# A change to a kernel

A Trainium2 kernel in raw Bass. Each change is traced through the code before it is run; then its result is given, and at the end why.

## The inputs

From the reference program:

~~~python
kernel_name = 'mk_xattn_ffn_d1_seqx_r2_69ca5d'
~~~

The reference program's inputs, by name, type and shape:

~~~text
x: float32 [1, 4096, 512]
ctx_768: float32 [1, 3202, 384]
mask_BxS_bf1: bool [1, 4096]
mask_BxS2_bf1: bool [1, 3202]
L0_xattn_Wq: float32 [512, 128]
L0_xattn_Wk: float32 [384, 128]
L0_xattn_Wv: float32 [384, 512]
L0_xattn_W_film_in: float32 [512, 1024]
L0_xattn_b_film_in: float32 [1024]
L0_xattn_W_film_out: float32 [512, 1024]
L0_xattn_b_film_out: float32 [1024]
L0_xattn_g_norm_in: float32 [512]
L0_xattn_b_norm_in: float32 [512]
L0_xattn_g_norm_out: float32 [512]
L0_xattn_b_norm_out: float32 [512]
L0_xattn_g_ffn: float32 [512]
L0_xattn_b_ffn: float32 [512]
L0_xattn_W1: float32 [512, 2048]
L0_xattn_b1: float32 [2048]
L0_xattn_W2: float32 [2048, 512]
L0_xattn_b2: float32 [512]
L0_xattn_log_dt: float32 [512]
L0_xattn_A_re: float32 [512, 64]
L0_xattn_A_im: float32 [512, 64]
L0_xattn_C_re: float32 [512, 64]
L0_xattn_C_im: float32 [512, 64]
L0_xattn_D_skip: float32 [512]
L0_xattn_mod_gate: float32 []
L0_ffn_w1: float32 [2048, 512]
L0_ffn_conv_w: float32 [2048, 1, 3]
L0_ffn_conv_b: float32 [2048]
L0_ffn_w2: float32 [512, 2048]
~~~

## The kernel

This version passes the check below. Parts that the changes do not touch are left out, as marked.

~~~python
import math
from contextlib import ExitStack
import numpy as np
import concourse.bass as bass
from concourse import mybir
F32 = mybir.dt.float32
BF16 = mybir.dt.bfloat16
F32R = mybir.dt.float32r
I32 = mybir.dt.int32
U8 = mybir.dt.uint8
ALU = mybir.AluOpType
ACT = mybir.ActivationFunctionType
AX = mybir.AxisListType
P = 128
T, D = 4096, 512
G, DV = 3202, 384
# ... lines 17 to 21 left out
TILES = T // P
# ... lines 23 to 25 left out
VC = DV // P
# ... lines 27 to 35 left out
BANK = 512
SCORE_CHUNKS = -(-G // BANK)
ROUND = 1.5 * 2 ** 23
def phase_scope(nc):
    scope = ExitStack()
    def sb(name, shape, dt=F32):
        return scope.enter_context(nc.sbuf_tensor(name, shape, dt))
    def ps(name, shape, dt=F32):
        return scope.enter_context(nc.psum_tensor(name, shape, dt))
# ... lines 45 to 48 left out
def after(m, b):
    return (m + 1, 0) if b else (m, 1)
def key_rows(h):
    at = h % 2 * 2 * DH
    return slice(at, at + DH), slice(at + DH, at + 2 * DH), slice(h * DH, (h + 1) * DH)
def prepare(nc, sem, const, a, KT, mean, dram, wide_rows):
    scope, sb, ps = phase_scope(nc)
# ... lines 56 to 65 left out
    with scope:
# ... lines 67 to 77 left out
        film = sb("film_prep", [P, VC, BANK])
        gate = sb("gate_prep", [P, 1])
        fb = sb("fb_prep", [P, 2, 8])
# ... lines 81 to 95 left out
        W = sb("W_prep", [P, LEVELS + 1, 2, PAIRS])
# ... lines 97 to 115 left out
        with nc.Block() as block:
            @block.sync
            def _(sp):
# ... lines 119 to 132 left out
                def load_ring(q):
                    if q >= 2:
                        sp.wait_ge(s["mp_done"], uses_to(q - 2))
                    if q in FILMS:
                        side, half = divmod(q // 2, 2)
# ... lines 138 to 144 left out
                def store_product(q):
                    sp.wait_ge(s["mp_read"], uses_to(q))
                    if q in FILMS:
                        side, half = divmod(q // 2, 2)
                        sp.dma_start(dram["wf_" + SIDES[side]][:, :, half * D:(half + 1) * D], film[:]).then_inc(s["film_stored"], 16)
                    else:
                        k = q // 2
                        sp.dma_start(dram["b1"][k * BANK:(k + 1) * BANK].unsqueeze(0), row[:, k % 2]).then_inc(s[f"row_stored{k % 2}"], 16)
                for j, name in enumerate(("A_re", "A_im", "C_re", "C_im")):
                    sp.dma_start(sc[:, j], a[name + "_pairs"]).then_inc(s["small_in"], 16)
                for e in range(2):
                    sp.dma_start(sc[NS * e:NS * (e + 1), 4], a["log_dt_pairs"][e, :].partition_broadcast(NS)).then_inc(s["small_in"], 16)
# ... lines 157 to 159 left out
                sp.dma_start(gate[:], a["mod_gate"].partition_broadcast(P)).then_inc(s["film_rows_in"], 16)
                for k, side in enumerate(SIDES):
                    sp.dma_start(fb[:, k], a["b_film_" + side].rearrange("(p e) -> p e", e=8)).then_inc(s["film_rows_in"], 16)
# ... lines 163 to 182 left out
                sp.wait_ge(s["fb_ready"], 1)
                sp.dma_start(dram["fb"].rearrange("j (p e) -> p j e", e=8), fb[:]).then_inc(s["fb_stored"], 16)
# ... lines 185 to 193 left out
            def _(pool):
# ... lines 195 to 220 left out
                pool.dma_start(dram["W"][:, :, :, :], W[:]).then_inc(s["tables_stored"], 16)
# ... lines 222 to 226 left out
            def _(dve):
# ... lines 228 to 289 left out
                def film_offsets():
# ... lines 291 to 293 left out
                    dve.sem_inc(s["fb_ready"], 1)
# ... lines 295 to 338 left out
                def factors():
# ... lines 340 to 354 left out
                    dve.sem_inc(s["root_wanted"], 1)
# ... lines 356 to 362 left out
                def first_root():
# ... lines 364 to 367 left out
                    dve.sem_inc(s["root_wanted"], 1)
                def second_root():
# ... lines 370 to 378 left out
                    dve.sem_inc(s["tables_ready"], 1)
# ... lines 380 to 415 left out
            def _(act):
# ... lines 417 to 437 left out
                def copy_product(q):
                    if q in FILMS:
                        if q:
                            act.wait_ge(s["film_stored"], 16 * (q // 2))
                        for c in range(VC):
                            u = bank_use(q, c)
                            act.wait_ge(s["mp_done"], u + 1)
                            nc.scalar.activation(film[:, c, :], mp[u % 2][:], ACT.Copy, scale=gate[:, 0:1]).then_inc(s["mp_read"], 1)
# ... lines 446 to 589 left out
    at = TABLE + VC * 2 * D
    return wide[:, at:at + D], wide[:, at + D:at + 2 * D]
def attention(nc, sem, block, const, a, KT, dram, wide, passed_on):
    scope, sb, ps = phase_scope(nc)
    ident, ones = const["ident"], const["ones"]
    with scope:
        ctx = sb("ctx", [P, GC, DV])
        hidden = wide[:, 2 * G:2 * G + -(-G // 4)].bitcast(I8)[:, 0:G]
        S = sb("S", [P, 2, H, G])
# ... lines 599 to 646 left out
        def _(sp):
# ... lines 648 to 654 left out
            sp.dma_start(mask8, a["mask2"].partition_broadcast(P)).then_inc(s["mask_in"], 16)
# ... lines 656 to 664 left out
            sp.wait_ge(s["e_used"], H * TILES + 2)
            film_in, (gain, offset) = film_in_of(wide), norm_in_of(wide)
            sp.dma_start(film_in, dram["wf_in"][:, :, :]).then_inc(passed_on["film_in"], 16)
            sp.dma_start(gain, a["g_norm_in"].partition_broadcast(P)).then_inc(passed_on["norm_in"], 16)
            sp.dma_start(offset, a["b_norm_in"].partition_broadcast(P)).then_inc(passed_on["norm_in"], 16)
        @block.gpsimd
        def _(pool):
# ... lines 672 to 676 left out
            def turn(n, b, last=False):
# ... lines 678 to 691 left out
                for j in range(SCORE_CHUNKS):
                    nc.gpsimd.tensor_tensor(S[:, b, 0, chunk(j)], S[:, b, 0, chunk(j)], S[:, b, 3, chunk(j)],
                                            ALU.add).then_inc(s["summed"], 1)
# ... lines 695 to 700 left out
        def _(dve):
# ... lines 702 to 711 left out
            def segments(n, b, h):
                dve.wait_ge(s["score_copied"], GROUPS * n + SCORE_CHUNKS * (pair_of(h) + 1) + 2)
                dve.sem_inc(s["passed"], 1)
# ... lines 715 to 752 left out
            def check(n, b):
                dve.wait_ge(s["flags_copied"], n + 1)
                dve.sem_inc(s["passed"], 1)
# ... lines 756 to 761 left out
                dve.sem_inc(s["tops_final"], 1)
# ... lines 763 to 776 left out
            dve.sem_inc(s["e_used"], 2)
# ... lines 778 to 791 left out
            dve.wait_ge(s["summed01"], SCORE_CHUNKS * TILES)
            for j in range(SCORE_CHUNKS):
                nc.vector.tensor_tensor(S[:, 1, 0, chunk(j)], S[:, 1, 0, chunk(j)], S[:, 1, 2, chunk(j)], ALU.add).then_inc(s["last_summed"], 1)
        @block.scalar
        def _(act):
            act.sem_inc(s["score_copied"], 2)
            act.sem_inc(s["turn_copied"], 2)
            act.sem_inc(s["u_stored"], 16)
            act.sem_inc(s["u_copied"], 1)
            def copy_scores(n, b, p, j):
                act.wait_ge(s["score_done"], GROUPS * n + SCORE_CHUNKS * p + j + 1)
# ... lines 803 to 828 left out
            def copy_turned(n, b, g):
                act.wait_ge(s["turned"], TURNS * n + g + 1)
# ... lines 831 to 838 left out
            def copy_context(n):
                act.wait_ge(s["times_done"], TURNS * (n + 1) + 2)
                act.sem_inc(s["passed"], 1)
                act.wait_ge(s["u_stored"], 16 * (n + 1))
                act.sem_inc(s["passed"], 1)
                nc.scalar.activation(u[:], up[:, 0:DV], ACT.Copy, scale=tmask[:, bass.ds(n, 1)]).then_inc(s["u_copied"], 1)
                act.wait_ge(s["u_copied"], n + 2)
                act.sem_inc(s["passed"], 1)
                act.dma_start(dram["u"][bass.ts(n, P), :], u[:]).then_inc(s["u_stored"], 16)
# ... lines 848 to 905 left out
            with act.Fori(0, STEADY // UNROLL) as i:
                for j in range(UNROLL):
                    turn(UNROLL * i + FIRST + j, (FIRST + j) % 2)
            for n in range(TILES - 1, TILES + 3):
                turn(n, n % 2)
        @block.tensor
        def _(pe):
            pe.sem_inc(s["times_done"], 2)
            def scores(n, b, p, j):
                if p == 0 and j == 0:
                    pe.wait_ge(s[f"q_in{b}"], 16 * 4 * ((n - b) // 2 + 1) if isinstance(n, int) else 16 * 2 * (n - b) + 16 * 4)
                if not isinstance(n, int) or n >= 2:
                    if p == 0:
                        pe.wait_ge(s["summed01"], SCORE_CHUNKS * (n - 2) + j + 1)
                        pe.wait_ge(s["summed02"], SCORE_CHUNKS * (n - 2) + j + 1)
                    else:
                        pe.wait_ge(s["summed"], SCORE_CHUNKS * (n - 2) + j + 1)
                pe.wait_ge(s["score_copied"], GROUPS * n + SCORE_CHUNKS * p + j + 1)
                w = chunk(j).stop - chunk(j).start
                for part in range(2):
                    for e, h in enumerate((1, 2) if p == 0 else (0, 3)):
                        at = slice(h % 2 * 2 * DH, (h % 2 + 1) * 2 * DH)
# ... lines 928 to 936 left out
            def turn_attention(n, b, g):
                if isinstance(n, int) and n == TILES - 1:
                    pe.wait_ge(s["last_summed"], g + 1)
                else:
                    pe.wait_ge(s["summed"], TURNS * n + g + 1)
# ... lines 942 to 946 left out
                last.then_inc(s["turned"], 1)
# ... lines 948 to 1007 left out
            with pe.Fori(0, STEADY // UNROLL) as i:
                for j in range(UNROLL):
                    turn(UNROLL * i + FIRST + j, (FIRST + j) % 2)
            for n in range(TILES - 1, TILES + 2):
                turn(n, n % 2)
    return s
def modulate(nc, sem, block, attended, const, a, W, root_table, powers, first_tables, X, dram, wide, passed_on):
    scope, sb, ps = phase_scope(nc)
    GP = PART // 2
    PIECE = 16
# ... lines 1018 to 1038 stand in the diff
        wg = early[:, 0:VC * D].rearrange("p (c n) -> p c n", c=VC)
        wb = early[:, VC * D:2 * VC * D].rearrange("p (c n) -> p c n", c=VC)
        fbg = early[:, 2 * VC * D:2 * VC * D + 2 * D]
        by_power = M.rearrange("p a b k w -> p (a b) (k w)").rearrange("p (a b) n -> p a b n", a=2)
        tp = [ps(f"mod_tp{k}", [P, VC, P]) for k in range(2)]
        fp = [ps(f"mod_film{k}", [P, 2, BANK]) for k in range(2)]
        x_by_channel = X[:].rearrange("p c d -> p (c d)").rearrange("p (d c) -> p d c", c=TILES)
        s = {n: sem("mod_" + n) for n in (
            "fb_in", "tables_in", "xin0", "xin1", "uin0", "uin1", "x_read", "u_turned", "uT_high", "uT_ready", "film_done", "film_read",
            "std_wanted", "std_ready", "signs_made", "fb_scaled", "fb_ready", "w_split")}
        @block.sync
        def _(sp):
            def load(m, b):
                n = 2 * m + b
                if n >= 2:
                    sp.wait_ge(s["u_turned"], n + 1)
                if n >= TILES - 4:
                    sp.wait_ge(attended["u_stored"], 16 * (n + 2))
# ... lines 1057 to 1081 stand in the diff
            pool.drain()
            pool.wait_ge(passed_on["norm_in"], 32)
            pool.wait_ge(s["fb_in"], 16)
            nc.gpsimd.tensor_tensor(fbg[0:2, D:2 * D], fb[:, 0:D], offset[0:2], ALU.mult)
# ... lines 1086 to 1091 stand in the diff
            once = W[:, LEVELS]
            for left, right, out in ((once, once, powers[:, 0]), (powers[:, 0], once, powers[:, 1]), (powers[:, 0], powers[:, 0], powers[:, 2])):
                for part in range(2):
                    g.tensor_tensor(by_power[:, 0, part], left[:, part], right[:, part], ALU.mult)
                    g.tensor_tensor(by_power[:, 1, part], left[:, part], right[:, 1 - part], ALU.mult)
                pool.drain()
                g.tensor_tensor(out[:, 0], by_power[:, 0, 0], by_power[:, 0, 1], ALU.subtract)
                g.tensor_tensor(out[:, 1], by_power[:, 1, 0], by_power[:, 1, 1], ALU.add)
                pool.drain()
            def step(Q, at, level, first, w, to):
                for part in range(2):
                    g.tensor_tensor(M[:, part, :, :, 0:w], Q[:, :, :, first:first + w],
                                    W[:, level, part, at].unsqueeze(1).unsqueeze(3).broadcast_to([P, 2, GP, w]), ALU.mult)
                pool.drain()
                g.tensor_tensor(Q[:, 0, :, to:to + w], M[:, 0, 0, :, 0:w], M[:, 1, 1, :, 0:w], ALU.subtract)
# ... lines 1107 to 1113 stand in the diff
                    pool.wait_ge(s["fb_ready"], 1)
                g.tensor_copy(Q[:, :, :, 0], root_table[:, :, at])
                pool.drain()
                step(Q, at, LEVELS, 0, 1, P)
                for level in range(LEVELS):
                    n = 1 << level
                    for first in range(0, n, PIECE):
                        step(Q, at, level, first, min(n, PIECE), n + first)
        @block.vector
        def _(dve):
            dve.sem_inc(s["x_read"], 2)
            def stats_of(m, b):
                dve.wait_ge(s[f"xin{b}"], 16 * (m + 1))
                nc.vector.bn_stats(stats[:, b], xt[:, b, :])
                dve.drain()
                nc.vector.bn_aggr(mv[:, b], stats[:, b]).then_inc(s["std_wanted"], 1)
            def low_u(m, b):
                dve.wait_ge(s["uT_high"], 2 * m + b + 1)
                nc.vector.tensor_tensor(uT[:, b, 1], tp[b][:, :, ::-1], uT[:, b, 0].bitcast(F32), ALU.subtract).then_inc(s["uT_ready"], 1)
            def film(m, b):
                n = 2 * m + b
                dve.wait_ge(s["std_ready"], n + 1)
                nc.vector.reciprocal(rstd[:, b:b + 1], rstd[:, b:b + 1])
                dve.wait_ge(s["film_done"], 2 * n + 1)
                nc.vector.scalar_tensor_tensor(part[:, b], xt[:, b], mv[:, b, 0:1], fp[b][:, 0, :], ALU.subtract, ALU.mult).then_inc(s["x_read"], 1)
                dve.drain()
                dve.wait_ge(s["film_done"], 2 * n + 2)
                nc.vector.scalar_tensor_tensor(x_by_channel[:, :, bass.ds(n, 1)], part[:, b].unsqueeze(2), rstd[:, b:b + 1], fp[b][:, 1, :].unsqueeze(2),
                                               ALU.mult, ALU.add).then_inc(s["film_read"], 1)
            every = [P, VC, D]
            dve.wait_ge(passed_on["norm_in"], 32)
            dve.wait_ge(passed_on["film_in"], 16)
            nc.vector.tensor_tensor(wg[:], wf[:, :, 0:D], gain[:].unsqueeze(1).broadcast_to(every), ALU.mult)
            nc.vector.tensor_tensor(wb[:], wf[:, :, 0:D], offset[:].unsqueeze(1).broadcast_to(every), ALU.mult)
            dve.drain()
            nc.vector.tensor_copy(wf_parts[:, 0, :, 0:D], wg[:])
            nc.vector.tensor_tensor(wb[:], wb[:], wf[:, :, D:2 * D], ALU.add)
            dve.drain()
            nc.vector.tensor_tensor(wf_parts[:, 1, :, 0:D], wg[:], wf_parts[:, 0, :, 0:D].bitcast(F32), ALU.subtract).then_inc(s["w_split"], 1)
            nc.vector.tensor_copy(wf_parts[:, 0, :, D:2 * D], wb[:])
            dve.drain()
            nc.vector.tensor_tensor(wf_parts[:, 1, :, D:2 * D], wb[:], wf_parts[:, 0, :, D:2 * D].bitcast(F32), ALU.subtract).then_inc(s["w_split"], 1)
# ... lines 1156 to 1174 stand in the diff
        def _(act):
            def root(m, b):
                act.wait_ge(s["std_wanted"], 2 * m + b + 1)
                nc.scalar.activation(rstd[:, b:b + 1], mv[:, b, 1:2], ACT.Sqrt, bias=eps2[:, 0:1], scale=1.0 + EPS).then_inc(s["std_ready"], 1)
            def high_u(m, b):
                act.wait_ge(s["u_turned"], 2 * m + b + 3)
                nc.scalar.activation(uT[:, b, 0], tp[b][:, :, ::-1], ACT.Copy).then_inc(s["uT_high"], 1)
            high_u(0, 0)
            act.wait_ge(s["signs_made"], 1)
            root(0, 0)
            with act.Fori(0, TILES // 2 - 1) as i:
                for b in range(2):
                    high_u(*after(i, b))
                    root(*after(i, b))
            high_u(TILES // 2 - 1, 1)
            root(TILES // 2 - 1, 1)
        @block.tensor
        def _(pe):
            pe.sem_inc(s["u_turned"], 2)
            pe.sem_inc(s["film_read"], 2)
            def turn_u(m, b):
                pe.wait_ge(s[f"uin{b}"], 16 * (m + 1))
                for c in range(VC):
                    last = nc.tensor.transpose(tp[b][:, c, :], u[:, b, c * P:(c + 1) * P], const["ident"][:])
                last.then_inc(s["u_turned"], 1)
            def film(m, b, first=False):
                n = 2 * m + b
                pe.wait_ge(s["uT_ready"], n + 1)
                pe.wait_ge(s["film_read"], n + 1)
                for half in range(2):
                    at = slice(half * D, (half + 1) * D)
                    if first:
                        pe.wait_ge(s["w_split"], half + 1)
                    for k, (x, w) in enumerate(((0, 0), (0, 1), (1, 0))):
                        for c in range(VC):
                            nc.tensor.matmul(fp[b][:, half, :], lhsT=uT[:, b, x, c, :], rhs=wf_parts[:, w, c, at], start=(k == 0 and c == 0), stop=False)
                    if first:
                        pe.wait_ge(s["fb_ready"], 1)
                    nc.tensor.matmul(fp[b][:, half, :], lhsT=minus_r[:], rhs=fb_parts[:, at], start=False, stop=True).then_inc(s["film_done"], 1)
            turn_u(0, 0)
            turn_u(0, 1)
            film(0, 0, first=True)
            with pe.Fori(0, TILES // 2 - 1) as i:
                for b in range(2):
                    turn_u(i + 1, b)
                    film(*after(i, b))
            film(TILES // 2 - 1, 1)
def film_of(wide):
    return wide[:, 0:VC * 2 * D].rearrange("p (c n) -> p c n", c=VC)
# ... lines 1224 to 1232 left out
LEVELS = 7
PAIRS = D // 2
CHUNKS = TILES
PART = 32
POWERS = 4
KROW = 2 * P
TABLE = 2 * (PART // 2) * (P + 1)
def s4d(nc, sem, const, a, W, root, powers, first_tables, X, dram, wide, passed_on):
    scope, sb, ps = phase_scope(nc)
    GP = PART // 2
    PARTS = D // PART
    RING = 4
    PIECE = 16
    SIDE = P // CHUNKS
    OUT = 4 * SIDE
    LOADS = 4
    AHEAD = 4
    UP = 2 * SIDE
    ROWS = GP // SIDE
    BLOCK = POWERS
# ... lines 1253 to 1259 stand in the diff
        R = M.rearrange("p a b c k w -> p (a b c k w)")
        turn = sb("s4_turn", [P, BLOCK, 2, 2, BOTH])
        hankel = sb("s4_hankel", [P, LOADS, SIDE, P])
        yT = sb("s4_yT", [P, 4, P])
        UT = yT.rearrange("p (h a) n -> p h a n", a=2)
        y = sb("s4_y", [P, CHUNKS, 2 * PART])
        Kz = sb("s4_Kz", [P, 2, ROWS, CHUNKS * SIDE + 2])
        Krow = sb("s4_Krow", [P, KROW])
        skip = sb("s4_skip", [P, PARTS])
# ... lines 1269 to 1275 left out
        s = {n: sem("s4_" + n) for n in (
            "skip_in", "row_set", "Kz_ready", "Q_ready", "turned", "QT_ready", "U_done", "UT_ready", "U_turned", "U_copied", "turn_ready",
            "K_done", "K_row", "K_stored", "h_in0", "h_in1", "h_in2", "h_in3", "h_used", "S_ready", "y_done", "yT_ready", "y_turned",
            "y_copied", "y_stored")}
        YG = PART // OUT
        HG = PART // SIDE
        TG = GP // 2
        UG = GP // UP
        def pairs(g):
            return slice(GP * g, GP * (g + 1))
        def both(G):
            return slice(BOTH * G, BOTH * (G + 1))
        with nc.Block() as block:
            @block.sync
            def _(sp):
# ... lines 1291 to 1297 left out
                def load(g, j):
# ... lines 1299 to 1301 left out
                    first = CHUNKS * (j % SIDE) + SIDE * (j // SIDE)
                    rows = dram["K"][g, first:first + SIDE, :]
                    skewed = bass.AP(tensor=rows.tensor, offset=rows.offset, ap=[[1, P], [KROW, SIDE], [1, P]])
                    sp.dma_start(hankel[:, j % LOADS], skewed).then_inc(s[f"h_in{j % LOADS}"], 16)
                for i in range(PARTS + 2):
                    g = i - 2
                    if g >= 0:
# ... lines 1309 to 1311 left out
                        if g % 2 == 0 and g:
                            sp.wait_ge(s["y_copied"], YG * g)
                            sp.dma_start(y_by_row[:, :, PART * (g - 2):PART * g], y[:]).then_inc(s["y_stored"], 16)
# ... lines 1315 to 1325 left out
                sp.dma_start(y_by_row[:, :, PART * (PARTS - 2):PART * PARTS], y[:]).then_inc(s["y_stored"], 16)
                sp.wait_ge(s["y_stored"], 16 * PARTS // 2)
            @block.gpsimd
            def _(pool):
# ... lines 1330 to 1333 left out
                def kernel_weights(g):
# ... lines 1335 to 1337 left out
                    for part in range(2):
                        for e in range(2):
                            at = slice(NS * e, NS * (e + 1))
# ... lines 1341 to 1345 left out
                def chunk_turn(G):
                    if G:
                        pool.wait_ge(s["S_ready"], 2 * G)
                    for to, source in ((turn[:, 0:1], W[:, LEVELS:]), (turn[:, 1:], powers)):
                        for part in range(2):
                            nc.gpsimd.tensor_copy(to[:, :, part, part], source[:, :, 0, both(G)])
                        nc.gpsimd.tensor_copy(to[:, :, 1, 0], source[:, :, 1, both(G)])
                        last = nc.gpsimd.tensor_scalar(to[:, :, 0, 1], source[:, :, 1, both(G)], -1.0, None, ALU.mult)
# ... lines 1354 to 1362 left out
            def _(dve):
                v = nc.vector
                def table(g):
                    b = g % RING
                    at = pairs(g)
                    def products(level, first, w, slot):
                        for part in range(2):
                            v.tensor_tensor(M[:, slot, part, :, :, 0:w], Q[b][:, :, :, first:first + w],
                                            W[:, level, part, at].unsqueeze(1).unsqueeze(3).broadcast_to([P, 2, GP, w]), ALU.mult)
                    def sums(to, w, slot):
                        v.tensor_tensor(Q[b][:, 0, :, to:to + w], M[:, slot, 0, 0, :, 0:w], M[:, slot, 1, 1, :, 0:w], ALU.subtract)
                        return v.tensor_tensor(Q[b][:, 1, :, to:to + w], M[:, slot, 0, 1, :, 0:w], M[:, slot, 1, 0, :, 0:w], ALU.add)
                    dve.drain()
                    if g >= RING:
                        dve.wait_ge(s["y_done"], YG * (g - RING + 1))
                    v.tensor_copy(Q[b][:, :, :, 0], root[:, :, at])
                    dve.drain()
                    products(LEVELS, 0, 1, 1)
                    products(0, 0, 1, 0)
                    dve.drain()
                    sums(P, 1, 1)
                    sums(1, 1, 0)
                    for level in range(1, LEVELS):
                        n = 1 << level
                        for first in range(0, n, 2 * PIECE):
                            dve.drain()
                            for slot in range(min(2, -(-n // PIECE))):
                                products(level, first + slot * PIECE, min(n, PIECE), slot)
                            dve.drain()
                            for slot in range(min(2, -(-n // PIECE))):
                                last = sums(n + first + slot * PIECE, min(n, PIECE), slot)
                    last.then_inc(s["Q_ready"], 1)
                def carry(first, halves):
                    G = first // 2
                    width = GP * halves
                    at = slice(GP * (first % 2), GP * (first % 2) + width)
                    blocks = S[:, G % 2, :, 0:CHUNKS, at].rearrange("p s (b j) n -> p s b j n", j=BLOCK)
                    def products(to, power, source, count):
                        for part in range(2):
                            v.tensor_tensor(to[:, part], source[:, part].unsqueeze(1).broadcast_to([P, 2, count, width]),
                                            turn[:, power - 1, part, :, at].unsqueeze(2).broadcast_to([P, 2, count, width]), ALU.mult)
# ... lines 1404 to 1407 left out
                    dve.wait_ge(s["U_copied"], UG * (first + halves))
                    dve.wait_ge(s["turn_ready"], G + 1)
                    r = room(0, BLOCKS)
                    for j in range(1, BLOCK):
                        products(r, 1, blocks[:, :, :, j - 1, :], BLOCKS)
# ... lines 1413 to 1418 left out
                    for k in range(1, BLOCKS):
                        v.tensor_tensor(r, blocks[:, :, k - 1, BLOCK - 1, :].unsqueeze(2).broadcast_to([P, 2, 2, width]), turn[:, BLOCK - 1, :, :, at], ALU.mult)
# ... lines 1421 to 1429 left out
                    products(r[0], 1, ends, BLOCKS - 1)
                    products(r[1], 2, ends, BLOCKS - 1)
                    dve.drain()
                    v.tensor_tensor(r[0][:, 0], r[0][:, 0], r[0][:, 1], ALU.add)
                    v.tensor_tensor(r[1][:, 0], r[1][:, 0], r[1][:, 1], ALU.add)
                    dve.drain()
                    add(0)
                    add(1)
                    dve.drain()
                    products(r[0], 3, ends, BLOCKS - 1)
                    dve.drain()
# ... lines 1441 to 1448 stand in the diff
                    table(2 * G + 2)
                    carry(2 * G, 2)
                    table(2 * G + 3)
                carry(PARTS - 2, 1)
                carry(PARTS - 1, 1)
                dve.wait_ge(s["S_ready"], PARTS)
            @block.scalar
            def _(act):
                act.wait_ge(s["row_set"], 2)
# ... lines 1458 to 1460 left out
                def copy_states(g, k):
                    act.wait_ge(s["U_turned"], UG * g + k + 1)
                    first = GP * (g % 2) + UP * k
                    for part in range(2):
                        last = nc.scalar.activation(S[:, g // 2 % 2, part, 1:CHUNKS + 1, first:first + UP].rearrange("p c (q k) -> p q k c", k=SIDE),
# ... lines 1466 to 1468 left out
                def gather(g):
                    for j in range(TG):
                        act.wait_ge(s["turned"], TG * g + j + 1)
# ... lines 1472 to 1485 left out
                def spread(g):
                    for j in range(YG + 1):
# ... lines 1488 to 1492 left out
                        if j:
# ... lines 1494 to 1496 left out
                            first = PART * (g % 2) + OUT * (j - 1)
                            nc.scalar.activation(y[:, :, first:first + OUT], yp[:].rearrange("p d c -> p c d"), ACT.Copy).then_inc(s["y_copied"], 1)
# ... lines 1499 to 1507 left out
            def _(pe):
                def gather(g):
                    b = g % RING
                    pe.wait_ge(s["Q_ready"], g + 1)
                    def turn_tables(j):
                        if TG * g + j >= 2:
                            pe.wait_ge(s["QT_ready"], TG * g + j - 1)
                        for k in range(2):
                            for part in range(2):
                                last = nc.tensor.transpose(tp[j % 2][:, 2 * k + part, :], Q[b][:, part, 2 * j + k, 1:P + 1], const["ident"][:])
                        last.then_inc(s["turned"], 1)
                    def sum_kernel(j):
# ... lines 1520 to 1523 left out
                        for part in range(2):
                            for k in range(2):
                                pair = 2 * j + k
                                at = CHUNKS * (pair % SIDE)
                                last = nc.tensor.matmul(ksp[at:at + CHUNKS, :], lhsT=Kz[:, part].rearrange("p r x -> p (r x)")[:, CHUNKS * pair:CHUNKS * (pair + 1)],
                                                        rhs=Q[b][:, part, pair, 0:P], start=(j < SIDE // 2 and part == 0),
# ... lines 1530 to 1541 left out
                    for j in range(TG):
# ... lines 1543 to 1548 left out
                        for e in range(2):
                            for k in range(2):
                                pair = 2 * j + k
                                at = CHUNKS * (pair % SIDE)
                                last = nc.tensor.matmul(utp[at:at + CHUNKS, pair // SIDE % 2, :, NS * e:NS * (e + 1)],
                                                        lhsT=x_by_channel[:, PART * g + 2 * pair + e, :],
# ... lines 1555 to 1561 left out
                def spread(g):
                    b = g % RING
                    pe.wait_ge(s["S_ready"], g + 1)
                    def products(j):
                        if YG * g + j >= 2:
                            pe.wait_ge(s["yT_ready"], YG * g + j - 1)
                        for q in range(OUT // SIDE):
                            load = j * (OUT // SIDE) + q
                            channels = [OUT * j + 2 * SIDE * (k // 2) + 2 * q + k % 2 for k in range(SIDE)]
                            pe.wait_ge(s[f"h_in{load % LOADS}"], 16 * (HG // LOADS * g + load // LOADS + 1))
                            for k, d in enumerate(channels):
                                last = nc.tensor.matmul(ytp[j % 2][CHUNKS * k:CHUNKS * (k + 1), q, :], lhsT=x_by_channel[:, PART * g + d, :],
                                                        rhs=hankel[:, load % LOADS, k, :], start=True, stop=False)
                            last.then_inc(s["h_used"], 1)
                            for part in range(2):
                                for k, d in enumerate(channels):
                                    at = slice(NS * (d % 2), NS * (d % 2 + 1))
                                    last = nc.tensor.matmul(ytp[j % 2][CHUNKS * k:CHUNKS * (k + 1), q, :],
                                                            lhsT=S[at, g // 2 % 2, part, 0:CHUNKS, GP * (g % 2) + d // 2],
                                                            rhs=Q[b][at, part, d // 2, 0:P], start=False, stop=(part == 1))
                        last.then_inc(s["y_done"], 1)
# ... lines 1583 to 1616 left out
def feed_forward(nc, sem, const, a, mean, dram, both, passed_on):
    scope, sb, ps = phase_scope(nc)
# ... lines 1619 to 1623 left out
    with scope:
# ... lines 1625 to 1633 left out
        fb = both["lead"][:, 0:2 * D]
# ... lines 1635 to 1689 left out
        with nc.Block() as block:
            @block.sync
            def _(sp):
# ... lines 1693 to 1741 left out
                def load_lead():
# ... lines 1743 to 1748 left out
                    sp.dma_start(early_step, dram["rowstep"][0:BIT_STEP + 2].partition_broadcast(P)).then_inc(s["lead_in"], 16)
# ... lines 1750 to 1753 left out
                sp.dma_start(fb[:], dram["fb"][0, :].partition_broadcast(P)).then_inc(s["fb_in"], 16)
# ... lines 1755 to 1763 left out
                for n in rows:
                    sp.dma_start(rows[n][:], a[n].partition_broadcast(P)).then_inc(s["rows_in"], 16)
# ... lines 1766 to 1809 left out
            def _(pool):
# ... lines 1811 to 1814 left out
                pool.wait_ge(s["fb_in"], 16)
# ... lines 1816 to 1853 left out
                for k in range(QUAD):
                    nc.gpsimd.tensor_tensor(xt[:, 0, k], xt[:, 0, k], fb[:, D:2 * D], ALU.add).then_inc(s["shifted"], 1)
                pool.wait_ge(s["rows_in"], 16 * 3)
                bias(0)
                for g in range(QUADS + 1):
                    if g:
                        back(g - 1)
                    if g == QUADS - 1:
                        pool.wait_ge(s["lead_in"], 32)
                        pool.wait_ge(s["u_turned"], QUAD * QUADS)
                        nc.gpsimd.tensor_tensor(early_rows, early_q, early_step.unsqueeze(1).broadcast_to([P, DC, BIT_STEP + 2]), ALU.mult).then_inc(s["early_rows"], 1)
# ... lines 1865 to 1869 left out
            def _(dve):
                def low_u(g, k):
                    dve.wait_ge(s["uT_high"], QUAD * g + k + 1)
                    nc.vector.tensor_tensor(uT[1], fl[0][:, 0:DV].rearrange("p (c t) -> p c t", t=P), uT[0].bitcast(F32),
                                            ALU.subtract).then_inc(s["uT_low"], 1)
# ... lines 1875 to 1952 left out
                def quantise_x(g):
# ... lines 1954 to 1958 left out
                    dve.sem_inc(s["xt_free"], 1)
# ... lines 1960 to 2016 left out
                def first_low_u(k):
                    dve.wait_ge(s["uT_high"], k + 1)
                    to = first_uT[k % 2]
# ... lines 2020 to 2055 left out
                dve.wait_ge(s["fb_in"], 16)
# ... lines 2057 to 2138 left out
            def _(act):
# ... lines 2140 to 2142 left out
                def store_edges():
# ... lines 2144 to 2146 left out
                    for end in (0, T + 1):
                        act.dma_start(dram["rowstep"][end:end + 1].unsqueeze(0), edge[:]).then_inc(s["rowstep_stored"], 16)
# ... lines 2149 to 2178 left out
                def turn(g):
                    for f in range(FC):
                        F = FC * g + f
# ... lines 2182 to 2273 left out
            def _(pe):
# ... lines 2275 to 2284 left out
                def film(g, k):
                    n = QUAD * g + k
                    pe.wait_ge(s["uT_low"], n + 1)
                    if k == 0 and g:
                        pe.wait_ge(s["hT_low"], n)
                    for half in range(2):
                        terms = [(x_part, w_part, c) for x_part, w_part in TERMS for c in range(VC)]
                        for j, (x_part, w_part, c) in enumerate(terms):
                            last = nc.tensor.matmul(fl[half][:], lhsT=uT[x_part][:, c, :], rhs=wf[w_part][:, c, half * D:(half + 1) * D],
                                                    start=(j == 0), stop=(j == len(terms) - 1))
                    last.then_inc(s["film_done"], 1)
# ... lines 2296 to 2318 left out
                def first(F):
# ... lines 2320 to 2371 left out
                def turn(g):
                    for f in range(FC):
                        F = FC * g + f
# ... lines 2375 to 2459 left out
def bit_feed_forward(nc, sem, const, a, mean, dram, out, both, passed_on):
    scope, sb, ps = phase_scope(nc)
# ... lines 2462 to 2467 left out
    DEEP = 4
# ... lines 2469 to 2472 left out
    with scope:
# ... lines 2474 to 2517 left out
        with nc.Block() as block:
            @block.sync
            def _(sp):
                def load(n):
# ... lines 2522 to 2527 left out
                    sp.dma_start(rowstep[:, 0:w], dram["rowstep"][STEP * n:STEP * n + w].partition_broadcast(P)).then_inc(s["q_in"], 16)
# ... lines 2529 to 2607 left out
            def _(dve):
# ... lines 2609 to 2614 left out
                def add_taps(i):
# ... lines 2616 to 2618 left out
                    for k in range(1, 3):
                        dve.drain()
                        for e in range(2):
                            f = 2 * j + e
                            to = conv[:, j % DEEP, e, 0:w]
# ... lines 2624 to 2760 left out
            def _(pe):
                pe.wait_ge(s["set"], 1)
                def first(i):
# ... lines 2764 to 2792 left out
                def second(i):
                    n, part_of = divmod(i, JC)
                    k, half = divmod(part_of, 2)
# ... lines 2796 to 2801 left out
                    if half == 0 and QUAD * n + k >= 2:
                        pe.wait_ge(s["y_ready"], QUAD * n + k - 1)
                    for f in range(JC * half, JC * (half + 1)):
                        last = nc.tensor.matmul(out_at[n][k][0:r, :], lhsT=gq[:, n % 2, f, r * k:r * (k + 1)], rhs=W2q[:, f, :], start=(f == 0), stop=(f == FC - 1))
                    if half:
# ... lines 2807 to 2820 left out
                for i in range(JC * (BLOCKS - 2) + SECOND_AT):
                    if 2 <= i < ALL:
                        first(i)
# ... lines 2824 to 2838 left out
def xattn_ffn(nc, a, out):
    whole = ExitStack()
    with whole:
        held = []
        def sem(name):
            held.append(nc.alloc_semaphore(name=name))
# ... lines 2845 to 2849 left out
        def sb(name, shape, dt=F32):
            return whole.enter_context(nc.sbuf_tensor(name, shape, dt))
        dram = {
            "xt": nc.dram_tensor("scratch_xt", (T, D), F32).ap(),
            "qt": nc.dram_tensor("scratch_qt", (2, P, T), F32).ap(),
            "u": nc.dram_tensor("scratch_u", (T, DV), F32).ap(),
            "x2": nc.dram_tensor("scratch_x2", (T, D), F32).ap(),
            "qT": nc.dram_tensor("scratch_qT", (P, DC, T + 2 * MARGIN), BF16).ap(),
            "wf_in": nc.dram_tensor("scratch_wf_in", (P, VC, 2 * D), F32).ap(),
            "wf_out": nc.dram_tensor("scratch_wf_out", (P, VC, 2 * D), F32).ap(),
            "fb": nc.dram_tensor("scratch_fb", (2, 2 * D), F32).ap(),
            "W": nc.dram_tensor("scratch_W", (P, LEVELS + 1, 2, PAIRS), F32).ap(),
            "root": nc.dram_tensor("scratch_root", (P, 2, PAIRS), F32).ap(),
            "b1": nc.dram_tensor("scratch_b1", (HID,), F32).ap(),
            "K": nc.dram_tensor("scratch_K", (D // PART, P, KROW), F32).ap(),
            "rowstep": nc.dram_tensor("scratch_rowstep", (T + 2,), F32).ap(),
            "y": nc.dram_tensor("scratch_y", (T, D), F32).ap(),
            "w1l": nc.dram_tensor("scratch_w1l", (HID // P, P, D), F32).ap(),
            "w2l": nc.dram_tensor("scratch_w2l", (HID // P, P, D), F32).ap(),
            "w1q": nc.dram_tensor("scratch_w1q", (P, DC, HID), BF16).ap(),
            "w2q": nc.dram_tensor("scratch_w2q", (P, HID // P, D), BF16).ap(),
# ... lines 2871 to 2889 left out
        passed_on = {n: nc.alloc_semaphore(name="both_" + n) for n in ("film_in", "norm_in", "wf_in", "u_in", "last_q_stored")}
        keys = ExitStack()
        KT = keys.enter_context(nc.sbuf_tensor("KT", [P, H // 2, G], F32R))
        prepare(nc, sem, const, a, KT, mean, dram, wide)
        end_phase()
        rows = ExitStack()
        layer = ExitStack()
        with nc.Block() as block:
            attended = attention(nc, sem, block, const, a, KT, dram, wide, passed_on)
            keys.close()
            X = rows.enter_context(nc.sbuf_tensor("X", [P, TILES, D], F32))
            layer.enter_context(nc.sbuf_tensor("end_of_ctx", [P, 8], F32))
            W = layer.enter_context(nc.sbuf_tensor("W", [P, LEVELS + 1, 2, PAIRS], F32))
            root = layer.enter_context(nc.sbuf_tensor("root", [P, 2, PAIRS], F32))
            powers = layer.enter_context(nc.sbuf_tensor("powers", [P, POWERS - 1, 2, PAIRS], F32))
# ... lines 2905 to 2910 stand in the diff
        end_phase()
        layer.close()
        rows.close()
        both = {"wide": wide, "lead": sb("both_lead", [P, 3 * D]), "W1": sb("both_W1", [P, DC, HID], F32R), "parts": sb("both_parts", [P, 2 * DC * (BIT_STEP + 2)], F32R),
                "taps": sb("both_taps", [P, HID // P, 3]), "tap_bias": sb("both_tap_bias", [P, HID // P]),
                "hidden": whole.enter_context(nc.psum_tensor("both_hidden", [P, 2, BANK], F32)),
                "acc": whole.enter_context(nc.psum_tensor("both_acc", [P, QUAD, BANK], F32))}
        feed_forward(nc, sem, const, a, mean, dram, both, passed_on)
        end_phase()
        bit_feed_forward(nc, sem, const, a, mean, dram, out, both, passed_on)
def kernel(**inputs):
# ... lines 2922 to 2927 left out
    def turned(v):
# ... lines 2929 to 2931 left out
    def rows_turned(v):
        return v.reshape(TILES, P, D)[:, ::-1].reshape(T, D)
    layouts = {"x": [("x", lambda v: v.reshape(T, D)), ("x_turned", rows_turned)], "ctx_768": [("ctx", None), ("ctx_t", turned)], "mask_BxS_bf1": [("mask1_rows", lambda v: v.reshape(TILES, P).T)], "mask_BxS2_bf1": [("mask2", None)],
               "L0_ffn_w1": [("ffn_w1_t", turned)], "L0_ffn_w2": [("ffn_w2_t", turned)], "L0_xattn_Wv": [("Wv_t", turned)],
# ... lines 2936 to 2958 left out
~~~

## The check

Each version is built for the chip and then run in the instruction-level simulator with its race detector on. The run must end, and the outputs must be finite and agree with the reference within bounds. A version can fail by a data race, a semaphore race, a deadlock, NaN or inf, wrong values, a read of memory that it has not written, or a refusal by the build. The simulator fills memory that was never written with NaN and refuses most reads of bytes that still belong to an earlier tile.

## Change 1, to the kernel above

~~~diff
--- before.py
+++ after.py
@@ -1018,21 +1018,21 @@
     with scope:
         u = sb("mod_u", [P, 2, DV])
         xt = sb("mod_xt", [P, 2, D])
-        minus = sb("mod_minus", [P, P])
-        minus_r = sb("mod_minus_r", [P, P], F32R)
+        M = sb("mod_M", [P, 2, 2, GP, PIECE])
+        fb = M.rearrange("p a b k w -> p (a b k w)")[0:2]
+        wf_parts = sb("mod_wf_parts", [P, 2, VC, 2 * D], F32R)
+        own_M = sb("mod_own_M", [P, 2, 2, GP, PIECE])
+        fb_high = own_M.rearrange("p a b k w -> p (a b k w)")[0:2].bitcast(F32R)
+        fb_parts = sb("mod_fb_parts", [P, 2 * D], F32R)
         eps2 = sb("mod_eps2", [P, 1])
         is_low = sb("mod_is_low", [2, 1])
         stats = sb("mod_stats", [P, 2, 6])
         mv = sb("mod_mv", [P, 2, 2])
         rstd = sb("mod_rstd", [P, 2])
+        minus = sb("mod_minus", [P, P])
         uT = sb("mod_uT", [P, 2, 2, VC, P], F32R)
-        M = sb("mod_M", [P, 2, 2, GP, PIECE])
-        sb("mod_gap", [P, 1088])
-        wf_parts = sb("mod_wf_parts", [P, 2, VC, 2 * D], F32R)
-        fb_high = sb("mod_fb_high", [2, 2 * D], F32R)
-        fb_parts = sb("mod_fb_parts", [P, 2 * D], F32R)
+        minus_r = sb("mod_minus_r", [P, P], F32R)
         part = sb("mod_part", [P, 2, D])
-        fb = part.rearrange("p b d -> p (b d)")[0:2]
         wf = film_in_of(wide)
         gain, offset = norm_in_of(wide)
         early = first_tables[2].rearrange("p a k t -> p (a k t)")
@@ -1057,25 +1057,24 @@
                 sp.dma_start(u[:, b], dram["u"][n * P:(n + 1) * P, :]).then_inc(s[f"uin{b}"], 16)
                 sp.wait_ge(s["x_read"], n + 1)
                 sp.dma_start(xt[:, b], a["x_turned"][n * P:(n + 1) * P, :]).then_inc(s[f"xin{b}"], 16)
-            sp.wait_ge(attended["summed"], SCORE_CHUNKS * (TILES - 1))
+            sp.wait_ge(attended["last_summed"], SCORE_CHUNKS)
+            sp.dma_start(fb, dram["fb"][1, :].partition_broadcast(2)).then_inc(s["fb_in"], 16)
+            sp.wait_ge(attended["turned"], SCORE_CHUNKS * TILES)
             sp.wait_ge(attended["u_stored"], 16 * (TILES - 3))
             load(0, 0)
             load(0, 1)
-            sp.wait_ge(attended["last_summed"], SCORE_CHUNKS)
-            sp.dma_start(fb[:], dram["fb"][1, :].partition_broadcast(2)).then_inc(s["fb_in"], 16)
-            sp.wait_ge(attended["turned"], SCORE_CHUNKS * TILES)
             sp.dma_start(W[:], dram["W"][:, :, :, :]).then_inc(s["tables_in"], 16)
             sp.dma_start(root_table[:], dram["root"][:, :, :]).then_inc(s["tables_in"], 16)
             for n in range(2, TILES):
                 load(n // 2, n % 2)
         @block.gpsimd
         def _(pool):
+            pool.wait_ge(attended["last_summed"], SCORE_CHUNKS)
             nc.gpsimd.memset(eps2[:], EPS * EPS)
             nc.gpsimd.memset(minus[:], 0.0)
             nc.gpsimd.memset(is_low[:], 1.0)
             nc.gpsimd.memset(fbg[:], 0.0)
             pool.drain()
-            pool.wait_ge(attended["last_summed"], SCORE_CHUNKS)
             nc.gpsimd.memset(minus[0:2], -1.0)
             nc.gpsimd.tensor_copy(fb_parts[:], fbg[:])
             nc.gpsimd.memset(is_low[0:1], 0.0).then_inc(s["signs_made"], 1)
@@ -1086,6 +1085,7 @@
             nc.gpsimd.tensor_tensor(fbg[0:2, 0:D], fb[:, 0:D], gain[0:2], ALU.mult)
             pool.drain()
             nc.gpsimd.tensor_tensor(fbg[0:2, D:2 * D], fbg[0:2, D:2 * D], fb[:, D:2 * D], ALU.add).then_inc(s["fb_scaled"], 1)
+            pool.drain()
             pool.wait_ge(attended["turned"], SCORE_CHUNKS * TILES)
             pool.wait_ge(s["tables_in"], 32)
             g = nc.gpsimd
@@ -1107,7 +1107,7 @@
                 last = g.tensor_tensor(Q[:, 1, :, to:to + w], M[:, 0, 1, :, 0:w], M[:, 1, 0, :, 0:w], ALU.add)
                 pool.drain()
                 return last
-            for t, Q in enumerate(first_tables):
+            for t, Q in enumerate(first_tables[:3]):
                 at = slice(GP * t, GP * (t + 1))
                 if t == 1:
                     pool.wait_ge(s["w_split"], 2)
@@ -1156,19 +1156,40 @@
             dve.wait_ge(s["signs_made"], 1)
             nc.vector.tensor_copy(minus_r[:], minus[:])
             dve.wait_ge(s["fb_scaled"], 1)
-            nc.vector.tensor_copy(fb_high[:], fbg[0:2])
+            nc.vector.tensor_copy(fb_high, fbg[0:2])
             dve.drain()
-            nc.vector.scalar_tensor_tensor(fb_parts[0:2], fb_high[:].bitcast(F32), is_low[:, 0:1], fbg[0:2], ALU.mult, ALU.subtract).then_inc(s["fb_ready"], 1)
+            nc.vector.scalar_tensor_tensor(fb_parts[0:2], fb_high.bitcast(F32), is_low[:, 0:1], fbg[0:2], ALU.mult, ALU.subtract).then_inc(s["fb_ready"], 1)
             low_u(0, 0)
             stats_of(0, 0)
-            with dve.Fori(0, TILES // 2 - 1) as i:
-                for b in range(2):
-                    low_u(*after(i, b))
-                    stats_of(*after(i, b))
-                    film(i, b)
-            low_u(TILES // 2 - 1, 1)
-            stats_of(TILES // 2 - 1, 1)
-            film(TILES // 2 - 1, 0)
+            own = first_tables[3]
+            at = slice(GP * 3, GP * 4)
+            STEPS = [(LEVELS, 0, 1, P)] + [(level, first, min(1 << level, PIECE), (1 << level) + first)
+                                           for level in range(LEVELS) for first in range(0, 1 << level, PIECE)]
+            def products(k):
+                level, first, w, to = STEPS[k]
+                for half in range(2):
+                    nc.vector.tensor_tensor(own_M[:, half, :, :, 0:w], own[:, :, :, first:first + w],
+                                            W[:, level, half, at].unsqueeze(1).unsqueeze(3).broadcast_to([P, 2, GP, w]), ALU.mult)
+            def sums(k):
+                level, first, w, to = STEPS[k]
+                nc.vector.tensor_tensor(own[:, 0, :, to:to + w], own_M[:, 0, 0, :, 0:w], own_M[:, 1, 1, :, 0:w], ALU.subtract)
+                nc.vector.tensor_tensor(own[:, 1, :, to:to + w], own_M[:, 0, 1, :, 0:w], own_M[:, 1, 0, :, 0:w], ALU.add)
+            dve.wait_ge(attended["u_stored"], 16 * (TILES + 1))
+            for n in range(TILES - 1):
+                m, b = divmod(n, 2)
+                low_u(*after(m, b))
+                stats_of(*after(m, b))
+                film(m, b)
+                if n == 0:
+                    dve.wait_ge(s["tables_in"], 32)
+                    nc.vector.tensor_copy(own[:, :, :, 0], root_table[:, :, at])
+                k, half = divmod(n - 1, 2)
+                if 0 <= n - 1 < 2 * len(STEPS):
+                    dve.drain()
+                    if half == 0:
+                        products(k)
+                    else:
+                        sums(k)
             film(TILES // 2 - 1, 1)
             dve.drain()
         @block.scalar
@@ -1253,7 +1274,7 @@
     BLOCKS = CHUNKS // BLOCK
     BOTH = 2 * GP
     with scope:
-        Q = first_tables + [sb("s4_Q3", [P, 2, GP, P + 1])]
+        Q = first_tables
         S = sb("s4_S", [P, 2, 2, CHUNKS + 1, BOTH])
         QT = sb("s4_QT", [P, 2, 4, P])
         M = sb("s4_M", [P, 2, 2, 2, GP, PIECE])
@@ -1441,8 +1462,7 @@
                     v.tensor_tensor(r[0][:, 0], r[0][:, 0], r[0][:, 1], ALU.add)
                     dve.drain()
                     add(2).then_inc(s["S_ready"], halves)
-                dve.sem_inc(s["Q_ready"], 3)
-                table(3)
+                dve.sem_inc(s["Q_ready"], 4)
                 carry(0, 1)
                 carry(1, 1)
                 for G in range(1, PARTS // 2 - 1):
@@ -2905,6 +2925,7 @@
             first_tables = [wide[:, TABLE * g:TABLE * (g + 1)].rearrange("p (a k t) -> p a k t", a=2, t=P + 1) for g in range(2)]
             third_table = layer.enter_context(nc.sbuf_tensor("third_table", [P, 2, PART // 2, P + 1], F32))
             first_tables.append(third_table)
+            first_tables.append(layer.enter_context(nc.sbuf_tensor("fourth_table", [P, 2, PART // 2, P + 1], F32)))
             modulate(nc, sem, block, attended, const, a, W, root, powers, first_tables, X, dram, wide, passed_on)
         end_phase()
         s4d(nc, sem, const, a, W, root, powers, first_tables, X, dram, wide, passed_on)
~~~

### Trace

1. Hunks, in order.
 - The `modulate` buffers are reordered. `minus` and `minus_r` move, `mod_gap` goes, `own_M` is new, `fb` becomes a view of `M`, and `fb_high` a view of `own_M`.
 - SP: the `fb` load comes first, and both tile loads now follow `last_summed` and `turned`.
 - Pool: the `last_summed` wait precedes all memsets, one drain is added, and only three tables are built.
 - DVE: the `Fori` becomes a Python loop that interleaves table 3 into `first_tables[3]`.
 - s4d: `Q = first_tables`, `Q_ready` is incremented by 4, and `table(3)` is gone.
 - Top level: `fourth_table` is allocated.

2. Addresses, in fp32 words from the start of the attention's `S`. KT (6404 words, padded to 6408) plus ctx (26*384 = 9984) is 16392. X (16384) plus `end_of_ctx` (8) is also 16392, so `W` starts where `S` starts. This takes `S` to be allocated directly after `ctx`, as printed. Slot 1 of `S` has head 0 at [12808,16010), head 1 to 19212, head 2 to 22414 and head 3 to 25616.
 - W [0,4096), root to 4608, powers to 6144, third_table to 10272, fourth_table to 14400.
 - u to 15168, xt to 16192, M to 17216, wf_parts to 23360, own_M to 24384, fb_parts to 25408.
 - The small tiles reach 25456, minus 25584, uT 27120, minus_r 27248, part 28272.
The old layout ended at 25232, inside `S`. Now most of `uT`, and all of `minus_r` and `part`, lie past it.

3. Does anything overwrite `S[:,1,0]` while PE still transposes it for tile 31? `fourth_table`, `u` and `xt` overlap [12808,16010). SP executes `wait_ge(attended["turned"], SCORE_CHUNKS * TILES)`, 7*32 = 224, before `load(0, 0)`. DVE writes `own` only after `tables_in` >= 32, whose DMAs SP issues after that same wait. M starts at 16192, above head 0, so the early `fb` load does not touch it. No overlap is left unguarded here.

4. The early `fb` load goes into M, in head 1's bytes. The last DVE adds wait `summed01` at 7*32, and SP waits `last_summed` 7, so head 1 has been consumed. What of `wf_parts`, whose end [22414,23360) now enters head 3? DVE writes it after its own last adds. Those adds read and write `S[:,1,0]`, the bytes Pool's add under `summed01` also writes, and PE's turn of tile 31 waits for `last_summed`. A correct sum therefore needs that Pool add ordered before the last DVE adds, and the only printed wait there is `summed01`. The last-turn body of Pool is omitted, but for the add that increments `summed01` this follows from that wait. The new writes come later still.

5. Pool memsets of eps2, is_low and minus now fall in head 3's tail. The moved `pool.wait_ge(attended["last_summed"], SCORE_CHUNKS)` precedes them. `fb_parts` is copied after that wait and a drain. The order of `minus` memset, drain, `minus[0:2]` remains.

6. Aliasing of `fb` and `M`: M holds 2*2*16*16 = 1024 words, and `fb` needs 2D = 1024. Pool reads `fb` in three operations, the last being the add into `fbg[0:2, D:2 * D]`. Then `by_power` overwrites M. The added `pool.drain()` stands between them, and `fb_in` covers the DMA. DVE reads `fbg`, not `fb`.

7. Aliasing of `fb_high` and `own_M`: the readers and writers are all DVE. `fb_high` is copied, drained and read by `scalar_tensor_tensor`. `products(0)` writes own_M first at n = 1, after film's drain and the explicit one. The F32R view is written by a rounding copy and bitcast back for reading, so dtypes match the former tile.

8. DVE loop by hand. STEPS has 1 + (5 + 2 + 4) = 12 entries, needing 24 half-steps.
 - n = 0: low_u and stats for tile 1, film(0,0), the wait on `tables_in`, and the copy of column 0.
 - n = 1: k=0, half=0, drain, products of level 7 from column 0.
 - n = 2: sums into column 128.
 - n = 12: k=5, half=1, sums of level 4? Entries are (7), levels 0,1,2,3,4, so index 5 is level 3's successor at level 4 with width 16, writing columns 16..31.
 - n = 23, 24: k=11, level 6, first=48, w=16, to=112, columns 112..127.
 - n = 30: no table work, tile 31 is prepared and film(15,0) runs; then film(15,1).
Every half-step has a drain before it, covering both the read of fresh columns and reuse of own_M. The Trainium skill's Vector page warns that back-to-back dependent DVE operations can read stale data, so these drains matter. At n = 0, `divmod(-1,2)` is excluded by `0 <= n - 1`. `part` is not shadowed, since the helper loops use `half`. `at` = 48..63 is pair group 3, as `pairs(3)` gives.

9. Can the new `u_stored` wait hang? The semaphore starts with 16 and gets 32 stores of 16: 528 = 16*(32+1). ACT issues those before modulate's ACT work, and they do not need the modulate DVE. PE's film(0) needs `w_split` and `fb_ready`, both incremented before this wait. SP's tables come before load(2), which waits `u_turned` >= 3, and PE supplies that from its two seeds plus turn_u(0,0). Nothing circular appears.

10. s4d: `Q_ready` reaches 4 without a DVE table, and PE waits g+1. Table 3 was finished at n = 24, with a final `dve.drain()` and `end_phase`. Its columns are 0, 128 and 1..127, all written. The next builds are tables 4 and 5 in slots 0 and 1, so RING still fits. `M` in s4d is separately allocated. The 4128-word table moves from s4d to the layer, with no extra space there.

11. The bytes past `S`: which attention tiles lie in [25616,28272)? Those allocations are in omitted lines.
 - `part` and X are written after `attended["u_stored"]` reaches 528, so every output store and the PE and ACT work behind it is complete.
 - `uT[:,0,0]` is written by ACT after u_turned 3, behind PE's attention stream. An outstanding store from the attention's `u` tile would be unguarded if it lay in the first 768 words of uT.
 - `minus_r` is written by DVE after `signs_made`, which follows only `last_summed`; PE and ACT may still be using turned probabilities then.
Which tiles those are cannot be fixed from print. The arrangement keeps the early-written small tiles within S and gives `part` the full-store wait, but that does not prove the two placements.

12. Correction to step 8: index 5 is level 4 itself (index 1 is level 0), reading columns 0..15 and writing 16..31; the result stands.

13. Weighing: table arithmetic, semaphore counts, drains and the S overlaps all hold. The riskiest new access is the write to `minus_r` and early `uT` past the end of S, with no printed line deciding it. Otherwise the riskiest is `xt` over `S[:,1,0]`, closed by SP's `turned` wait. The forecast is a pass; a data race on those outer bytes is the main alternative.

Verdict before the run: it passes the check (chance of passing: 73 in 100).

### Result

The version passed the check. It also gave the right result on a Trainium2 chip.

## Why change 1 passed

A near version failed with a data race:

~~~text
RaceCondition: Single-core race (core 0)
WRITE(mod_M) without proper synchronization with prior op READ(mod_M) which is Pool instruction #735, but this WRITE is only synchronized with Pool instructions through #734.
Prior Instruction I-7046 :  PL TensorTensor out=[dt.float32@third_table_set+3584:[[4128, 2], [1, 512]]] in=[dt.float32@third_table_set+3584:[[4128, 2], [1, 512]], dt.float32@mod_M_set+512:[[1024, 2], [1, 512]]] op=AluOpType.add  update:S[mod_fb_scaled]++1
Current Instruction I-7050 :  PL TensorTensor out=[dt.float32@mod_M_set+512:[[1024, 128], [1, 256]]] in=[dt.float32@W_set+3584:[[4096, 128], [1, 256]], dt.float32@W_set+3840:[[4096, 128], [1, 256]]] op=AluOpType.mult 
~~~

From that version to this one:

~~~diff
--- before.py
+++ after.py
@@ -1086,4 +1086,5 @@
             pool.drain()
             nc.gpsimd.tensor_tensor(fbg[0:2, D:2 * D], fbg[0:2, D:2 * D], fb[:, D:2 * D], ALU.add).then_inc(s["fb_scaled"], 1)
+            pool.drain()
             pool.wait_ge(attended["turned"], SCORE_CHUNKS * TILES)
             pool.wait_ge(s["tables_in"], 32)
~~~

The change makes `fb` a view of `M`: `fb = M.rearrange(...)[0:2]`, where the old kernel took `fb` from `part`. Pool's last read of `fb`, the add of `fb[:, D:2 * D]` that increments `fb_scaled`, is thus soon followed by the power products, which write `by_power`, another view of `M`. The added `pool.drain()` stands between them.

The near version lacks only that line. Its message names the pair. I-7046 reads `mod_M_set+512` and updates `mod_fb_scaled`. I-7050 writes `mod_M_set+512`, which is `by_power[:, 1, 0]` of the first power, with W level 7 as its inputs (+3584 and +3840). The write is synchronized only through Pool #734, and the read is #735. The waits on `turned` and `tables_in` between them do not cover the add. The first product writes words 0 to 255, which overlap only `fb[:, 0:D]`, and those reads lie before an earlier drain.

The deciding rule comes from the message: the checker does not accept Pool program order as ordering this write after the read. The GPSIMD page says consecutive Pool instructions are no barrier between different cores. Both operands here start at partition 0, so core 0 serves partitions 0 and 1 in each. Harm on a chip from the near version is unclear and not run.

The trace in hindsight. The forecast was right. Step 6 decided it: it named the last read of `fb`, the overwrite by `by_power` and the added drain, the exact pair in the near version's message. Step 13 ranked `minus_r` and early `uT` as riskiest instead.

Step 8's unclear level for index 5 was settled by step 12. Recounted: `own_M` ends at 24384, `part` at 28272, there are 12 entries and 24 half-steps, and `u_stored` reaches 528.

Step 2 assumed that `S` follows `ctx` directly. Step 4's Pool ordering and step 11's tiles past `S` rested on left-out lines. The pass shows that the checker finds no race in either place, but it does not show which line orders them.

To carry over. When a short-lived Pool operand becomes a view of a scratch tile that Pool overwrites later, find its last read and check for a `pool.drain()` between it and the first overlapping write. A wait on a semaphore whose increment is not itself ordered after that read's completion, as with `turned` and `tables_in` here, does not cover it.
